# A change to a kernel

A Trainium2 kernel in raw Bass. Each change is traced through the code before it is run; then its result is given, and at the end why.

## The inputs

From the reference program:

~~~python
kernel_name = 'mk_gps_d2_gnn_r8_1b6e70'
~~~

The reference program's inputs, by name, type and shape:

~~~text
x: float32 [2500, 256]
src: int32 [42500]
dst: int32 [42500]
edge_type_8: int32 [42500]
L0_gnn_basis: float32 [4, 256, 256]
L0_gnn_comp: float32 [8, 4]
L0_gnn_loop_weight: float32 [256, 256]
L0_gnn_bias_param: float32 [256]
L0_mix_Wqkv: float32 [768, 256]
L0_mix_bqkv: float32 [768]
L0_mix_Wproj: float32 [256, 256]
L0_mix_bproj: float32 [256]
L0_mix_temperature: float32 [1, 8, 1, 1]
L0_ffn_gate_w: float32 [256, 8]
L0_ffn_gate_b: float32 [8]
L0_ffn_W1: float32 [8, 256, 512]
L0_ffn_b1: float32 [8, 512]
L0_ffn_W2: float32 [8, 512, 256]
L0_ffn_b2: float32 [8, 256]
L1_gnn_W: float32 [8, 256, 64]
L1_gnn_a: float32 [8, 128]
L1_gnn_Wo: float32 [512, 256]
L1_gnn_bo: float32 [256]
L1_mix_Wq: float32 [256, 256]
L1_mix_Wkv: float32 [512, 256]
L1_mix_Wproj: float32 [256, 256]
L1_mix_bproj: float32 [256]
L1_ffn_Wr: float32 [256, 8]
L1_ffn_br: float32 [8]
L1_ffn_W1: float32 [8, 256, 256]
L1_ffn_b1: float32 [8, 256]
L1_ffn_g1: float32 [8, 256]
L1_ffn_be1: float32 [8, 256]
L1_ffn_m1: float32 [8, 256]
L1_ffn_v1: float32 [8, 256]
L1_ffn_W2: float32 [8, 256, 256]
L1_ffn_b2: float32 [8, 256]
L1_ffn_g2: float32 [8, 256]
L1_ffn_be2: float32 [8, 256]
L1_ffn_m2: float32 [8, 256]
L1_ffn_v2: float32 [8, 256]
L1_ffn_Wo: float32 [8, 256, 256]
L1_ffn_bo: float32 [8, 256]
~~~

## The kernel

This version passes the check below. Parts that the changes do not touch are left out, as marked.

~~~python
from contextlib import ExitStack, contextmanager
import concourse.bass as bass
from concourse import mybir
F32 = mybir.dt.float32
F16 = mybir.dt.float16
I32 = mybir.dt.int32
ALU = mybir.AluOpType
ACT = mybir.ActivationFunctionType
AX = mybir.AxisListType.X
ds = bass.ds
P = 128
N = 2500
T = -(-N // P)
NP = T * P
LAST = N - (T - 1) * P
D = 256
K = D // P
E = 42500
EP, EC = 125, 340
assert EP * EC == E
# ... lines 21 to 27 stand in the diff
UN = 6
NSUP = (E + T * (SUP * P - 1)) // (SUP * P)
NSUP = -(-NSUP // UN) * UN
NSLOT = NSUP * SUP
# ... lines 32 to 39 left out
        self.eng, self.sem, self.base, self.k = eng, sem, 0, 0
    def inc(self, ins):
        ins.then_inc(self.sem, 1)
        self.k += 1
# ... lines 44 to 53 left out
        self.base, self.k = start + n * per, 0
# ... lines 55 to 59 left out
def tensors(nc, ctx):
    def sb(name, shape, dt=F32):
        return ctx.enter_context(nc.sbuf_tensor(name, shape, dt))
    def ps(name, shape, dt=F32):
        return ctx.enter_context(nc.psum_tensor(name, shape, dt))
    sems = []
    def sem(name):
        sems.append(nc.alloc_semaphore(name))
        return sems[-1]
    @ctx.callback
    def _():
        nc.clear_and_free_semaphores(sems)
        nc.all_engine_barrier()
    return sb, ps, sem
def layernorm_stats(dve, link, st, stats, mean, var, taken=False):
# ... lines 75 to 84 left out
    link(dve.scalar_tensor_tensor(out=s[:, :, 3], in0=s[:, :, 0], scalar=0.25, in1=s[:, :, 0], op0=ALU.mult, op1=ALU.mult))
    link(dve.tensor_tensor(var[:, :], var[:, :], s[:, :, 3], ALU.add))
XR = 4
MARK = 49152.0
# ... lines 89 to 96 stand in the diff
        src_i = sb("src_i", [EP, EC], I32)
        et_i = sb("et_i", [EP, EC], I32)
# ... lines 99 to 111 stand in the diff
        need_i = sb("need_i", [SPREAD, 1], I32)
        cum = sb("cum", [SPREAD, 1])
        base = sb("base", [SPREAD, 1])
        start_i = sb("start_i", [SPREAD, EC], I32)
        start_h = sb("start_h", [SPREAD, EC], F16)
        begun = sb("begun", [T, NSUP], F16)
        stats = sb("stats", [P, T * 6])
        mean = sb("mean", [P, T])
        sd = sb("sd", [P, T])
        rstd = sb("rstd", [P, T])
# ... lines 122 to 137 stand in the diff
        b_in = sem("b_in")
        basis_in = sem("basis_in")
# ... lines 140 to 146 left out
        xT_stored = [sem(f"xT_stored{r}") for r in range(XR)]
        lv_ready = sem("lv_ready")
        qk_ready = sem("qk_ready")
        lv_used = sem("lv_used")
        qk_used = sem("qk_used")
        loop_added = sem("loop_added")
        qk_added = sem("qk_added")
        dst_in = sem("dst_in")
        edges_in = sem("edges_in")
# ... lines 156 to 161 stand in the diff
        counted = sem("counted")
        need_ready = sem("need_ready")
        prefixed = sem("prefixed")
        begun_ready = sem("begun_ready")
        tiles_found = sem("tiles_found")
        tiles_taken = sem("tiles_taken")
# ... lines 168 to 175 stand in the diff
        def _(sp):
            def load_x(g):
# ... lines 178 to 180 left out
            sp.dma_start(dst_i[:, :], io["dst"].rearrange("(p c) -> p c", p=EP)).then_inc(dst_in, 16)
            sp.dma_start(w_lv[:, :, 0:D], io["L0_gnn_loop_weight"].rearrange("(k p) o -> p k o", p=P)).then_inc(w_in, 16)
            sp.dma_start(w_lv[:, :, D:], io["wqkv0"][:, 2 * D:].rearrange("(k p) o -> p k o", p=P)).then_inc(w_in, 16)
            sp.dma_start(w_qk[:, :, :], io["wqkv0"][:, 0:2 * D].rearrange("(k p) o -> p k o", p=P)).then_inc(w_in, 16)
            sp.dma_start(src_i[:, :], io["src"].rearrange("(p c) -> p c", p=EP)).then_inc(edges_in, 16)
            sp.dma_start(et_i[:, :], io["edge_type_8"].rearrange("(p c) -> p c", p=EP)).then_inc(edges_in, 16)
# ... lines 187 to 189 left out
            sp.dma_start(st.x[:, first * D:(T - 1) * D].rearrange("p (t d) -> p t d", d=D),
                         io["x"][first * P:(T - 1) * P, :].rearrange("(t p) d -> p t d", p=P)).then_inc(x_in[NG - 1], 16)
# ... lines 192 to 202 stand in the diff
                if XR <= t < 2 * XR:
                    sp.wait_ge(xT_stored[t - XR], 16)
# ... lines 205 to 211 stand in the diff
            pool.memset(st.ident[:, :], 0.0).then_inc(made, 1)
# ... lines 213 to 223 stand in the diff
            pool.affine_select(out=before[:, :], in_=before[:, :], compare_op=ALU.is_gt, fill=0.0,
                               base=0, pattern=[[1, P]], channel_multiplier=-1).then_inc(made, 1)
            pool.affine_select(out=tiles_before[:, 0:32], in_=tiles_before[:, 0:32], compare_op=ALU.is_gt, fill=0.0,
# ... lines 227 to 263 stand in the diff
                for t in range(lo, hi):
# ... lines 265 to 267 left out
                dve.wait_ge(dv, link.base + link.k)
# ... lines 269 to 284 left out
            link.inc(dve.tensor_scalar(dst_i[:, :], dst_i[:, :], P - 1, None, ALU.bitwise_and))
            link(dve.tensor_copy(e_tile[:, :], e_i[:, :]))
            for t in range(T):
                last = dve.tensor_scalar(hot[:, t], e_tile[:, :], float(t), None, ALU.is_equal)
                if t % GT == GT - 1:
                    last.then_inc(tile_hot_ready, 1)
# ... lines 291 to 301 stand in the diff
            count = p_c[0:SPREAD, 0:EC]
            dve.wait_ge(counted, 1)
            link(dve.tensor_reduce(tcount[:, :], count, AX, ALU.add))
            link(dve.tensor_scalar(need_i[:, :], tcount[:, :], float(SUP * P - 1), None, ALU.add))
            link(dve.tensor_scalar(need_i[:, :], need_i[:, :], 8, None, ALU.logical_shift_right))
            link(dve.tensor_copy(need[:, :], need_i[:, :]))
            dve.sem_inc(need_ready, 1)
# ... lines 309 to 331 left out
            for t in range(T):
# ... lines 333 to 337 left out
                dve.wait_ge(dv, link.base + link.k)
                dve.sem_inc(slots_taken, 1)
# ... lines 340 to 342 left out
                    done += 3
# ... lines 344 to 353 stand in the diff
                act.wait_ge(var_ready, n)
                nc.scalar.activation(sd[:, lo:hi], sd[:, lo:hi], ACT.Sqrt).then_inc(sd_ready, 1)
            def turned(t):
                act.wait_ge(transposed, t + 1)
                if t >= XR:
                    act.wait_ge(lv_ready, t - XR + 1)
                    act.wait_ge(qk_ready, t - XR + 1)
                    act.wait_ge(xT_stored[t % XR], 16 * (t // XR))
                nc.scalar.copy(xT[:, t % XR], p_x[:, t % 2, 0:D]).then_inc(xT_ready, 1)
# ... lines 363 to 380 left out
            for t in range(T):
# ... lines 382 to 390 left out
                nc.scalar.copy(v1_t[:, :, t * (DH + 1):t * (DH + 1) + DH], p_lv[:, t % 2, D:].rearrange("p (h e) -> p h e", h=H))
# ... lines 392 to 397 stand in the diff
            def turn(t):
# ... lines 399 to 418 left out
            def put(t):
# ... lines 420 to 425 left out
                pe.matmul(out, spread[:, t], start_h[:, :], start=False, stop=True).then_inc(slots_put, 1)
            turn(0)
            pe.wait_ge(w_in, 48)
            for t in range(T):
                if t == 1:
                    count()
                if t == PREFIX_AT:
# ... lines 433 to 439 stand in the diff
                if t + 1 < T:
                    turn(t + 1)
                pe.wait_ge(xT_ready, t + 1)
                for out, w, used, ready in ((p_lv, w_lv, lv_used, lv_ready), (p_qk, w_qk, qk_used, qk_ready)):
                    if t >= 2:
                        pe.wait_ge(used, t - 1)
# ... lines 446 to 566 stand in the diff
                for q in range(4):
# ... lines 568 to 584 stand in the diff
GR = BATCH // SUP
assert NSLOT % BATCH == 0 and GR == 2
# ... lines 587 to 593 left out
def mix0_and_gather(nc, io, st):
    RING = 6
    BF16 = mybir.dt.bfloat16
    with ExitStack() as ctx:
        sb, ps, sem = tensors(nc, ctx)
# ... lines 599 to 621 left out
        dv = sem("dv2")
# ... lines 623 to 648 left out
        block = ctx.enter_context(nc.Block())
# ... lines 650 to 662 left out
        def _(sp):
            sp.dma_start(st.w_p0[:, :, :], io["wproj0"].rearrange("(k p) o -> p k o", p=P)).then_inc(st.w_in0, 16)
            sp.dma_start(st.b_a0[:, :], io["L0_mix_bproj"].partition_broadcast(P)).then_inc(st.w_in0, 16)
            sp.dma_start(st.b_b0[:, :], io["L0_gnn_bias_param"].partition_broadcast(P)).then_inc(st.w_in0, 16)
            sp.dma_start(st.w_g0[:, :, :], io["L0_ffn_gate_w"].rearrange("(k p) o -> p k o", p=P)).then_inc(st.w_g0_in, 16)
            sp.dma_start(st.b_g0[:, :], io["L0_ffn_gate_b"].partition_broadcast(P)).then_inc(st.w_g0_in, 16)
        @block.gpsimd
        def _(pool):
            for s in range(NBATCH):
                r = s % RING
                if s >= RING:
                    pool.wait_ge(agg_done, GR * (s - RING + 1))
                for j in range(BATCH):
                    at = s * BATCH + j
                    pool.indirect_dma_start(rows[:, r, j], None, st.h_rows,
                                            bass.IndirectOffsetOnAxis(ap=st.row_rel[:, at:at + 1], axis=0)).then_inc(gathered[r], 16)
        @block.vector
        def _(dve):
# ... lines 681 to 685 left out
            scale = float(DH) ** 0.25
# ... lines 687 to 695 left out
            for k in range(3):
                part = slice(k * DH, (k + 1) * DH)
# ... lines 698 to 1003 left out
        sb, ps, sem = tensors(nc, ctx)
# ... lines 1005 to 1010 left out
        dv = sem("dv3")
# ... lines 1012 to 1016 left out
        block = ctx.enter_context(nc.Block())
# ... lines 1018 to 1080 left out
        sb, ps, sem = tensors(nc, ctx)
# ... lines 1082 to 1085 left out
        xT = sb("xT_m", [P, 2, 2 * D])
# ... lines 1087 to 1107 left out
        base = sb("base_m", [P, NE])
# ... lines 1109 to 1115 left out
        hi_hot = sb("hi_hot_m", [P, NCH, NBM])
# ... lines 1117 to 1119 left out
        after = sb("after_m", [1, NBM, NE])
# ... lines 1121 to 1127 left out
        dv = sem("dv_m")
        made = sem("made_m")
# ... lines 1130 to 1142 left out
        hot_ready = sem("hot_ready_m")
        inverted = sem("inverted_m")
        block = ctx.enter_context(nc.Block())
# ... lines 1146 to 1267 left out
        def _(act):
            act.wait_ge(var_ready, 1)
            nc.scalar.activation(sd[:, :], sd[:, :], ACT.Sqrt).then_inc(sd_ready, 1)
            for q in range(T // 2):
                act.wait_ge(transposed, q + 1)
                if q > 1:
                    act.wait_ge(gated, 2 * (q - 1))
                nc.scalar.copy(xT[:, q % 2], p_t[:, q % 2]).then_inc(xT_ready, 1)
            act.wait_ge(lg_ready, 1)
            nc.scalar.activation(lg[:, :, :], lg[:, :, :], ACT.Exp).then_inc(ex_ready, 1)
# ... lines 1278 to 1315 left out
        sb, ps, sem = tensors(nc, ctx)
        xg = sb("xg", [P, RX, D])
        xT = sb("xT_g", [P, 2, D])
# ... lines 1319 to 1323 left out
        p_h = ps("p_hg", [P, 2, 512])
# ... lines 1325 to 1329 left out
        h_ready = sem("h_ready_g")
        h_copied = sem("h_copied_g")
# ... lines 1332 to 1336 left out
        scattered = sem("scattered")
        block = ctx.enter_context(nc.Block())
# ... lines 1339 to 1345 left out
            def scatter(k):
                pool.wait_ge(y_scaled, k + 1)
                if k:
                    pool.wait_ge(scattered, 16 * k)
                pool.indirect_dma_start(st.x_acc, bass.IndirectOffsetOnAxis(ap=st.to_tok[:, k:k + 1], axis=0),
                                        yo[:, k % RY], None, compute_op=ALU.add).then_inc(scattered, 16)
# ... lines 1352 to 1358 left out
        def _(sp):
            sp.wait_ge(scattered, 16 * NBM)
            for g in range(NBLK):
                sp.dma_start(st.x[:, g * BT * D:(g + 1) * BT * D].rearrange("p (t d) -> p t d", d=D),
                             st.x_acc[g * BT * P:(g + 1) * BT * P, :].rearrange("(t p) d -> p t d", p=P)).then_inc(st.x_back[g], 16)
# ... lines 1364 to 1459 left out
        sb, ps, sem = tensors(nc, ctx)
# ... lines 1461 to 1465 left out
        xT = sb("xT1", [P, 2, D])
# ... lines 1467 to 1488 left out
        p_h = ps("p_h1", [P, 512])
        p_kv = ps("p_kv1", [P, 512])
        p_q = ps("p_q1", [P, 512])
        p_c = ps("p_c1", [P, 2, 512])
        w_in = sem("w_in1")
        dv = sem("dv_front1")
# ... lines 1495 to 1500 left out
        h_ready = sem("h_ready1")
        h_copied = sem("h_copied1")
# ... lines 1503 to 1515 left out
        spread = sem("spread1")
# ... lines 1517 to 1523 left out
        block = ctx.enter_context(nc.Block())
# ... lines 1525 to 1545 left out
        def _(pool):
            pool.memset(st.acc[:, :], 0.0).then_inc(acc_cleared, 1)
            pool.wait_ge(acc_cleared, 1)
# ... lines 1549 to 1731 left out
        sb, ps, sem = tensors(nc, ctx)
        rows = sb("rows_z", [P, RING, SUP, H])
        idx = sb("idx_z", [P, RING, SUP], I32)
# ... lines 1735 to 1738 left out
        idx_ready = sem("idx_ready_z")
# ... lines 1740 to 1744 left out
        dv = sem("dv_z")
        sum_ready = sem("sum_ready")
        ln_ready = sem("ln_ready")
        block = ctx.enter_context(nc.Block())
# ... lines 1749 to 1795 left out
        def _(act):
            wide = act.value_load(st.wide_flag[0:1, 0:1], min_val=0, max_val=1)
            with act.If(wide > 0):
                act.wait_ge(sum_ready, 1)
                nc.scalar.activation(zsum[:, :], zsum[:, :], ACT.Ln).then_inc(ln_ready, 1)
# ... lines 1801 to 1823 left out
        sb, ps, sem = tensors(nc, ctx)
# ... lines 1825 to 1837 left out
        dv = sem("dv_g")
# ... lines 1839 to 1852 left out
        block = ctx.enter_context(nc.Block())
        @block.gpsimd
        def _(pool):
            for s in range(NBATCH):
                r = s % RING
                if s >= RING:
                    pool.wait_ge(agg_done, GR * (s - RING + 1))
                for j in range(BATCH):
                    at = s * BATCH + j
                    pool.indirect_dma_start(rows[:, r, j], None, st.g_table,
                                            bass.IndirectOffsetOnAxis(ap=st.row_src[:, at:at + 1], axis=0)).then_inc(gathered[r], 16)
        @block.sync
        def _(sp):
            for s in range(NBATCH):
                if s >= NR:
                    sp.wait_ge(ohT_ready, s - NR + 1)
                if s == 8:
                    sp.dma_start(st.w_o1[:, :, :], io["L1_gnn_Wo"].rearrange("(k p) o -> p k o", p=P)).then_inc(st.w_in1, 16)
                    sp.dma_start(st.w_p1[:, :, :], io["wproj1"].rearrange("(k p) o -> p k o", p=P)).then_inc(st.w_in1, 16)
                    sp.dma_start(st.b_o1[:, :], io["L1_gnn_bo"].partition_broadcast(P)).then_inc(st.w_in1, 16)
                    sp.dma_start(st.b_p1[:, :], io["L1_mix_bproj"].partition_broadcast(P)).then_inc(st.w_in1, 16)
                sp.dma_start(where[:, s % NR], st.d_table[s * BATCH:(s + 1) * BATCH, :].partition_broadcast(P)).then_inc(where_in[s % NR], 16)
# ... lines 1875 to 2011 left out
        sb, ps, sem = tensors(nc, ctx)
        w_o, w_p, b_o, b_p = st.w_o1, st.w_p1, st.b_o1, st.b_p1
        den = sb("den", [P, T, H])
        on = sb("on", [P, 2, HF])
        onT = sb("onT", [P, 2, HF])
        d_m = sb("d_m", [P, 2, H])
        at = sb("at", [P, 2, D])
# ... lines 2019 to 2023 left out
        p_s = ps("p_so", [P, 2, 512])
        p_o = ps("p_oo", [P, 2, 512])
        w_in = st.w_in1
        dv = sem("dvo")
# ... lines 2028 to 2042 left out
        block = ctx.enter_context(nc.Block())
        @block.sync
        def _(sp):
            sp.dma_start(st.w_g[:, :, :], io["L1_ffn_Wr"].rearrange("(k p) o -> p k o", p=P)).then_inc(st.par_in, 16)
            sp.dma_start(st.b_g[:, :], io["L1_ffn_br"].partition_broadcast(P)).then_inc(st.par_in, 16)
            sp.dma_start(st.bo[:, :], io["L1_ffn_bo"]).then_inc(st.par_in, 16)
            for n in PARS:
                sp.dma_start(st.par[n][:, :], io["ffn_" + n]).then_inc(st.par_in, 16)
            for e in range(NE):
                for w, name in ((st.f1, "L1_ffn_W1"), (st.f2, "L1_ffn_W2"), (st.f3, "L1_ffn_Wo")):
                    sp.dma_start(w[:, e], io[name][e].rearrange("(k p) o -> p k o", p=P)).then_inc(st.ffn_w_in[e], 16)
# ... lines 2054 to 2197 left out
def ffn1(nc, io, st):
    with ExitStack() as ctx:
        sb, ps, sem = tensors(nc, ctx)
# ... lines 2201 to 2214 left out
        dv = sem("dv_ffn")
# ... lines 2216 to 2239 left out
        block = ctx.enter_context(nc.Block())
# ... lines 2241 to 2253 left out
        def _(sp):
            for g in range(NBLK - 1):
                sp.wait_ge(y_used, (NE + 1) * (g + 1))
                sp.dma_start(io["out"][g * BT * P:(g + 1) * BT * P, :].rearrange("(t p) d -> p t d", p=P),
                             st.x[:, g * BT * D:(g + 1) * BT * D].rearrange("p (t d) -> p t d", d=D)).then_inc(x_out, 16)
            for j in range(BT):
                t = (NBLK - 1) * BT + j
                r = rows(STEPS - 1, j)
                sp.wait_ge(x_end, j + 1)
                sp.dma_start(io["out"][t * P:t * P + r, :], st.x[0:r, t * D:(t + 1) * D]).then_inc(x_out, 16)
            sp.wait_ge(x_out, 16 * (NBLK - 1 + BT))
# ... lines 2265 to 2346 left out
        def _(act):
# ... lines 2348 to 2363 left out
            def relu1(n):
                for s in range(K):
                    c = (n % NE) * K + s
                    act.wait_ge(p1_ready, K * n + s + 1)
                    nc.scalar.activation(h1[:, n % 2, s, 0:cols(n)], p_1[:, s, 0:cols(n)], ACT.Relu, bias=par["b1"][:, c:c + 1],
                                         scale=par["g1"][:, c:c + 1]).then_inc(h1_ready, 1)
            def relu2(n):
                if n > 1:
                    act.wait_ge(y_ready, sum_of(n - 2) + 1)
                for s in range(K):
                    c = (n % NE) * K + s
                    act.wait_ge(p2_ready, K * n + s + 1)
                    nc.scalar.activation(h2[:, n % 2, s, 0:cols(n)], p_2[:, s, 0:cols(n)], ACT.Relu, bias=par["b2"][:, c:c + 1],
                                         scale=par["g2"][:, c:c + 1]).then_inc(h2_ready, 1)
# ... lines 2378 to 2396 left out
        def _(pe):
# ... lines 2398 to 2418 left out
            def first(n):
                e, at = n % NE, (n // NE) * BT * P
# ... lines 2421 to 2451 left out
            def bias(n):
# ... lines 2453 to 2456 left out
                for j in range(BT):
                    r, at = rows(n, j), ((n // NE) * BT + j) * P
# ... lines 2459 to 2495 left out
def program(nc, io):
    with ExitStack() as ctx:
        st = Store()
        def sb(name, shape, dt=F32):
            return ctx.enter_context(nc.sbuf_tensor(name, shape, dt))
        st.x = sb("x", [P, T * D])
        st.ident = sb("ident", [P, P])
        st.iota = sb("iota", [P, P])
        st.w_g0 = sb("w_g0", [P, K, 8])
        st.b_g0 = sb("b_g0", [P, 8])
        st.w_in0 = ctx.enter_context(nc.semaphore("w_in0"))
        st.w_g0_in = ctx.enter_context(nc.semaphore("w_g0_in"))
        st.rowmask = sb("rowmask", [P, 1])
        st.stats = sb("x_stats", [P, T * 6])
        st.row_rel = sb("row_rel", [P, NSLOT], I32)
        st.row_src = sb("row_src", [P, NSLOT + 2 * SUP], I32)
        st.dloc = sb("dloc", [P, NSLOT + 2 * SUP])
        st.tile_of = sb("tile_of", [1, NSUP + 2], I32)
        st.h_table = nc.dram_tensor("h_table", (NP, R * D), F32).ap()
        st.h_rows = st.h_table.rearrange("n (r d) -> (n r) d", r=R)
        with ExitStack() as layer0:
            st.qk = layer0.enter_context(nc.sbuf_tensor("qk", [P, 2 * H * T * DH], F32))[:, :]
            st.v1 = layer0.enter_context(nc.sbuf_tensor("v1", [P, H * T * (DH + 1)], F32))[:, :]
# ... lines 2519 to 2538 stand in the diff
            mix0_and_gather(nc, io, st)
            out0(nc, io, st)
        st.moe_w_in = ctx.enter_context(nc.semaphore("moe_w_in"))
        st.x_back = [ctx.enter_context(nc.semaphore(f"x_back{g}")) for g in range(NBLK)]
        st.xn_table = nc.dram_tensor("xn_table", (NP, D), F32).ap()
        st.x_acc = nc.dram_tensor("x_acc", (NP + P, D), F32).ap()
# ... lines 2545 to 2555 left out
        st.g_table = nc.dram_tensor("g_table", (NP, ROW1), F32).ap()
        st.d_table = nc.dram_tensor("d_table", (NSLOT, P), mybir.dt.bfloat16).ap()
        st.z_table = nc.dram_tensor("z_table", (NP, H), F32).ap()
        with ExitStack() as gat:
# ... lines 2560 to 2562 left out
            st.wide_flag = gat.enter_context(nc.sbuf_tensor("wide_flag", [P, 1], I32))
# ... lines 2564 to 2606 left out
    io, fed = {}, {}
# ... lines 2608 to 2610 left out
        io[name] = nc.dram_tensor(f"in_{name}", a.shape, _mybir.dt.from_np(a.dtype), kind="ExternalInput").ap()
# ... lines 2612 to 2615 left out
~~~

## The check

Each version is built for the chip and then run in the instruction-level simulator with its race detector on. The run must end, and the outputs must be finite and agree with the reference within bounds. A version can fail by a data race, a semaphore race, a deadlock, NaN or inf, wrong values, a read of memory that it has not written, or a refusal by the build. The simulator fills memory that was never written with NaN and refuses most reads of bytes that still belong to an earlier tile. The race detector takes semaphore waits and drains, with what follows from them, as order. Queue order serves between TensorE's matmuls and transposes, except in the row-tile case below; on another engine it does not order a compute instruction's write after an earlier compute instruction's read, whatever the distance. It also counts as data races, when nothing orders them, two engines on one PSUM bank and 32-partition quadrant, reads included; two matmuls from different row tiles of one tiling mode into one bank and quadrant; and two Pool instructions in which different Q7 cores both read or both write the same 16 partitions, the cores being counted from each operand's start partition. A wait on an engine's compute instruction covers its earlier compute instructions. Most reads of SBUF or PSUM bytes last written under another tensor's name are refused, padding included.

## Change 1, to the kernel above

~~~diff
--- before.py
+++ after.py
@@ -21,7 +21,9 @@
 R = 8
 NB = 4
 CB = EC // T
-CW = CB + CB % 2
+PC = 9
+PW = PC + PC % 2
+SC = CB - PC
 H = 8
 DH = D // H
 SUP = 2
@@ -89,8 +91,9 @@
 SPREAD = 32 + T
 CQ = T - 1
 PREFIX_AT = 3
+SQ_AT = 12
 TILES_AT = 5
-def slots_and_dense(nc, io, st):
+def slots_and_front(nc, io, st):
     with ExitStack() as ctx:
         sb, ps, sem = tensors(nc, ctx)
         dst_i = sb("dst_i", [EP, EC], I32)
@@ -99,13 +102,27 @@
         e_a = sb("e_a", [EP, EC])
         e_i = sb("e_i", [EP, EC], I32)
         e_tile = sb("e_tile", [EP, EC], F16)
-        hot = sb("hot", [EP, T, EC], F16)
+        rec_f = sb("rec_f", [EP, EC])
+        idx = sb("idx", [EP, EC], I32)
+        wide_hot = sb("wide_hot", [EP, T * EC], F16)
+        hot = wide_hot[:, :].rearrange("p (t c) -> p t c", t=T)
+        hi_hot = wide_hot[:, 0:2 * PC * NSLOT].rearrange("p (u j s) -> p u j s", u=2, j=PC)
+        lo_rec = sb("lo_rec", [EP, 2, 2, P, PW], F16)
+        zero = sb("zero", [P, P], F16)
+        v_f = sb("v_f", [P, NSLOT])
+        v_i = sb("v_i", [P, NSLOT], I32)
+        v_j = sb("v_j", [P, NSLOT], I32)
+        ok_f = sb("ok_f", [P, NSLOT])
+        sq = sb("sq", [P, 2 * D])
+        cvec = sb("cvec", [P, 2 * H])
+        gvec = sb("gvec", [P, 2 * H])
         pos = sb("pos", [EP, EC])
         col_at = sb("col_at", [EP, CQ + SPREAD], F16)
         before = sb("before", [P, P], F16)
         tiles_before = sb("tiles_before", [P, SPREAD])
         ones_e = sb("ones_e", [SPREAD, EC], F16)
         spread = sb("spread", [SPREAD, T, EP], F16)
+        spread_t = sb("spread_t", [SPREAD, T])
         scan = sb("scan", [SPREAD, EC])
         tcount = sb("tcount", [SPREAD, 1])
         need = sb("need", [SPREAD, 1])
@@ -122,16 +139,20 @@
         xn = sb("xn", [P, 3, D])
         xT = sb("xT", [P, XR, D])
         loop_p = sb("loop_p", [P, 2, D])
-        basis = sb("basis", [P, NB, K, D])
+        h_out = sb("h_out", [P, 2, R * D])
+        basis = h_out[:, 0].rearrange("p (b k o) -> p b k o", b=NB, k=K)
+        w_lv = h_out[:, 1, 0:K * 2 * D].rearrange("p (k o) -> p k o", k=K)
+        w_qk = h_out[:, 1, K * 2 * D:].rearrange("p (k o) -> p k o", k=K)
         comp = sb("comp", [P, R * NB])
-        w_lv = sb("w_lv", [P, K, 2 * D])
-        w_qk = sb("w_qk", [P, K, 2 * D])
+        b_v = sb("b_v", [P, D])
         b_qk = sb("b_qk", [P, 2 * D])
         p_c = ps("p_c", [P, 512])
         p_s = ps("p_s", [P, 512])
+        p_rec = (p_c, p_s)
         p_x = ps("p_x", [P, 2, 512])
         p_lv = ps("p_lv", [P, 2, 512])
         p_qk = ps("p_qk", [P, 2, 512])
+        p_h = (p_lv[:, 0], p_lv[:, 1], p_qk[:, 0], p_qk[:, 1])
         x_cleared = sem("x_cleared")
         x_in = [sem(f"x_in{g}") for g in range(NG)]
         w_in = sem("w_in")
@@ -156,6 +177,7 @@
         made = sem("made")
         consts = sem("consts")
         spread_made = sem("spread_made")
+        spread_copied = sem("spread_copied")
         v1_made = sem("v1_made")
         dv = sem("dv")
         tile_hot_ready = sem("tile_hot_ready")
@@ -168,8 +190,25 @@
         start_ready = sem("start_ready")
         slots_put = sem("slots_put")
         slots_taken = sem("slots_taken")
+        w_rel_ready = sem("w_rel_ready")
+        idx_ready = sem("idx_ready")
+        table_cleared = sem("table_cleared")
+        scattered = [sem(f"rec_scattered{r}") for r in range(4)]
+        table_in = sem("table_in")
+        v_added = sem("v_added")
+        zeroed = sem("zeroed")
+        xT_in = st.xT_in
+        ss_ready = sem("ss_ready")
+        nrm_ready = sem("nrm_ready")
+        h_ready = sem("h_ready")
+        h_copied = sem("h_copied")
+        h_stored = [sem(f"h_stored{u}") for u in range(2)]
+        hot_ready = sem("hot_ready")
+        hot_used = sem("hot_used")
+        rec_ready = sem("rec_ready")
         block = ctx.enter_context(nc.Block())
         NCONST = 13
+        scattered_columns = [(t, j) for t in range(T) for j in range(SC)]
         qk_t = st.qk.rearrange("p (g n) -> p g n", g=2 * H)
         v1_t = st.v1.rearrange("p (h n) -> p h n", h=H)
         @block.sync
@@ -192,11 +231,13 @@
             sp.wait_ge(x_cleared, 1)
             sp.dma_start(st.x[0:LAST, (T - 1) * D:T * D], io["x"][(T - 1) * P:N, :]).then_inc(x_in[NG - 1], 16)
             sp.dma_start(b_qk[:, :], io["L0_mix_bqkv"][0:2 * D].partition_broadcast(P)).then_inc(b_in, 16)
+            sp.dma_start(b_v[:, :], io["L0_mix_bqkv"][2 * D:].partition_broadcast(P)).then_inc(b_in, 16)
             for b in range(NB):
                 sp.dma_start(basis[:, b], io["L0_gnn_basis"][b].rearrange("(k p) o -> p k o", p=P)).then_inc(basis_in, 16)
             sp.dma_start(comp[:, :], io["L0_gnn_comp"].rearrange("r b -> (r b)").partition_broadcast(P)).then_inc(basis_in, 16)
             sp.dma_start(st.temp[:, :], io["temp0"].partition_broadcast(P)).then_inc(basis_in, 16)
-            sp.dma_start(st.b_v[:, :], io["L0_mix_bqkv"][2 * D:].partition_broadcast(P)).then_inc(st.b_v_in, 16)
+            sp.wait_ge(zeroed, 2)
+            sp.dma_start(st.slot_table, v_f[:, :]).then_inc(table_cleared, 16)
             for t in range(T):
                 sp.wait_ge(xT_ready, t + 1)
                 sp.dma_start(st.xT_table[t * P:(t + 1) * P, :], xT[:, t % XR]).then_inc(xT_stored[t % XR], 16)
@@ -205,7 +246,20 @@
                     sp.dma_start(st.xT_f[:, t - XR], st.xT_table[(t - XR) * P:(t - XR + 1) * P, :]).then_inc(st.xT_in[t - XR], 16)
             for r in range(XR):
                 sp.wait_ge(xT_stored[r], 16 * (T // XR))
-            sp.wait_ge(basis_in, 16 * (NB + 2))
+            def load(t):
+                sp.wait_ge(h_ready, 4 * (t - XR + 1))
+                sp.dma_start(st.xT_f[:, t % XR], st.xT_table[t * P:(t + 1) * P, :]).then_inc(xT_in[t % XR], 16)
+            for t in range(T):
+                sp.wait_ge(h_copied, 4 * (t + 1))
+                sp.dma_start(st.h_table[t * P:(t + 1) * P, :], h_out[:, t % 2]).then_inc(h_stored[t % 2], 16)
+                if t + XR < T:
+                    load(t + XR)
+                if t == T - 2:
+                    for r in range(4):
+                        sp.wait_ge(scattered[r], 16 * (T * SC // 4))
+                    sp.dma_start(v_f[:, :], st.slot_table).then_inc(table_in, 16)
+            for u in range(2):
+                sp.wait_ge(h_stored[u], 16 * (T // 2))
         @block.gpsimd
         def _(pool):
             pool.memset(st.x[:, (T - 1) * D:T * D], 0.0).then_inc(x_cleared, 1)
@@ -213,11 +267,16 @@
             pool.memset(before[:, :], 1.0).then_inc(made, 1)
             pool.memset(tiles_before[:, :], 1.0).then_inc(made, 1)
             pool.memset(st.rowmask[:, :], 1.0).then_inc(made, 1)
-            pool.memset(spread[:, :, :], 0.0).then_inc(made, 1)
+            pool.memset(spread_t[:, :], 0.0).then_inc(made, 1)
             pool.memset(col_at[:, :], 0.0).then_inc(made, 1)
             pool.wait_ge(made, 6)
             pool.affine_select(out=st.ident[:, :], in_=st.ident[:, :], compare_op=ALU.not_equal, fill=1.0,
                                base=0, pattern=[[-1, P]], channel_multiplier=1).then_inc(consts, 1)
+            pool.affine_select(out=spread_t[:, :], in_=spread_t[:, :], compare_op=ALU.not_equal, fill=1.0,
+                               base=0, pattern=[[-1, T]], channel_multiplier=1).then_inc(made, 1)
+            pool.wait_ge(made, 7)
+            pool.affine_select(out=spread_t[:, :], in_=spread_t[:, :], compare_op=ALU.not_equal, fill=float(SUP * P),
+                               base=-32, pattern=[[-1, T]], channel_multiplier=1).then_inc(spread_made, 1)
             pool.memset(v1_t.rearrange("p h (t e) -> p h t e", t=T)[:, :, :, DH:DH + 1], 1.0).then_inc(v1_made, 1)
             pool.memset(col_at[:, CQ:CQ + 1], 1.0).then_inc(consts, 1)
             pool.memset(col_at[:, CQ + 32:CQ + 33], 1.0).then_inc(consts, 1)
@@ -227,37 +286,48 @@
                                base=0, pattern=[[1, 32]], channel_multiplier=-1).then_inc(consts, 1)
             pool.affine_select(out=tiles_before[:, 32:], in_=tiles_before[:, 32:], compare_op=ALU.is_gt, fill=0.0,
                                base=0, pattern=[[1, SPREAD - 32]], channel_multiplier=-1).then_inc(consts, 1)
-            pool.wait_ge(made, 7)
+            pool.wait_ge(made, 8)
             pool.affine_select(out=before[:, :], in_=before[:, :], compare_op=ALU.not_equal, fill=MARK,
                                base=0, pattern=[[-1, P]], channel_multiplier=1).then_inc(consts, 1)
             pool.iota(st.iota_s[:, :], pattern=[[1, NSLOT]], base=0, channel_multiplier=0, allow_small_or_imprecise_dtypes=True).then_inc(consts, 1)
             pool.memset(ones_e[:, :], 1.0).then_inc(consts, 1)
-            pool.affine_select(out=spread[:, :, :], in_=spread[:, :, :], compare_op=ALU.not_equal, fill=1.0,
-                               base=0, pattern=[[-1, T], [0, EP]], channel_multiplier=1).then_inc(made, 1)
-            pool.wait_ge(made, 8)
-            pool.affine_select(out=spread[:, :, :], in_=spread[:, :, :], compare_op=ALU.not_equal, fill=float(SUP * P),
-                               base=-32, pattern=[[-1, T], [0, EP]], channel_multiplier=1).then_inc(spread_made, 1)
             pool.affine_select(out=st.rowmask[:, :], in_=st.rowmask[:, :], compare_op=ALU.is_gt, fill=0.0,
                                base=LAST, pattern=[[0, 1]], channel_multiplier=-1).then_inc(consts, 1)
             pool.iota(st.iota[:, :], pattern=[[1, P]], base=0, channel_multiplier=0, allow_small_or_imprecise_dtypes=True).then_inc(consts, 1)
             pool.memset(st.dloc[:, NSLOT:], -1.0).then_inc(consts, 1)
             pool.memset(st.row_src[:, NSLOT:], 0).then_inc(consts, 1)
             pool.memset(st.tile_of[:, NSUP:], 0).then_inc(consts, 1)
-            pool.memset(st.slot_lo[:, :, CB:], 0.0)
-            pool.memset(st.rec_hi[:, :, CB:], 0.0)
-            pool.memset(st.rec_lo[:, :, CB:], 0.0)
-            pool.iota(st.iota_h[:, :, :], pattern=[[1, P], [0, CW]], base=0, channel_multiplier=0, allow_small_or_imprecise_dtypes=True)
-            pool.wait_ge(b_in, 16)
+            pool.memset(st.slot_lo[:, :, PC:], 0.0).then_inc(zeroed, 1)
+            pool.memset(st.rec_hi[:, :, PC:], 0.0).then_inc(zeroed, 1)
+            pool.memset(st.rec_lo[:, :, PC:], 0.0).then_inc(zeroed, 1)
+            def scatter(n):
+                t, j = scattered_columns[n]
+                at = t * CB + PC + j
+                pool.indirect_dma_start(st.slot_cells, bass.IndirectOffsetOnAxis(ap=idx[:, at:at + 1], axis=0),
+                                        rec_f[:, at:at + 1], None).then_inc(scattered[n % 4], 16)
+            pool.wait_ge(b_in, 32)
             for t in range(T):
+                if t == 4:
+                    pool.iota(st.iota_h[:, :, :], pattern=[[1, P], [0, PW]], base=0, channel_multiplier=0, allow_small_or_imprecise_dtypes=True).then_inc(zeroed, 1)
                 pool.wait_ge(lv_used, t + 1)
                 x = st.x[:, t * D:(t + 1) * D]
                 pool.tensor_tensor(x, x, loop_p[:, t % 2], ALU.add).then_inc(loop_added, 1)
+                v = v1_t[:, :, t * (DH + 1):t * (DH + 1) + DH]
+                pool.tensor_tensor(v, v, b_v[:, :].rearrange("p (h e) -> p h e", h=H), ALU.add).then_inc(v_added, 1)
                 pool.wait_ge(qk_used, t + 1)
                 part = qk_t[:, :, t * DH:(t + 1) * DH]
                 pool.tensor_tensor(part, part, b_qk[:, :].rearrange("p (g e) -> p g e", g=2 * H), ALU.add).then_inc(qk_added, 1)
+            pool.wait_ge(table_cleared, 16)
+            pool.wait_ge(idx_ready, 1)
+            for n in range(T * SC):
+                scatter(n)
         @block.vector
         def _(dve):
             link = Link(dve, dv)
+            dve.memset(zero[:, :], 0.0).then_inc(zeroed, 1)
+            dve.memset(v_f[:, :], 0.0).then_inc(zeroed, 1)
+            dve.wait_ge(spread_made, 1)
+            dve.tensor_copy(spread[:, :, :], spread_t[:, :].unsqueeze(2).broadcast_to([SPREAD, T, EP])).then_inc(spread_copied, 1)
             def norm(lo, hi):
                 s = stats[:, lo * 6:hi * 6].rearrange("p (t c) -> p t c", c=6)
                 m, v = mean[:, lo:hi], sd[:, lo:hi]
@@ -291,11 +361,12 @@
             dve.wait_ge(edges_in, 32)
             link(dve.tensor_scalar(e_a[:, :], src_i[:, :], float(R * P), 1.0, ALU.mult, ALU.add))
             link(dve.scalar_tensor_tensor(out=e_a[:, :], in0=et_i[:, :], scalar=float(P), in1=e_a[:, :], op0=ALU.mult, op1=ALU.add))
+            link.inc(dve.tensor_tensor(rec_f[:, :], e_a[:, :], dst_i[:, :], ALU.add))
             link(dve.tensor_tensor(e_i[:, :], e_a[:, :], dst_i[:, :], ALU.add))
             link.inc(dve.tensor_scalar(src_i[:, :], e_i[:, :], 11, None, ALU.logical_shift_right))
             link(dve.tensor_scalar(et_i[:, :], e_i[:, :], 2047, None, ALU.bitwise_and))
-            link.inc(dve.tensor_copy(st.rec_hi[:, :, 0:CB], src_i[:, :].rearrange("p (t c) -> p t c", t=T)))
-            link.inc(dve.tensor_copy(st.rec_lo[:, :, 0:CB], et_i[:, :].rearrange("p (t c) -> p t c", t=T)))
+            link.inc(dve.tensor_copy(st.rec_hi[:, :, 0:PC], src_i[:, :].rearrange("p (t c) -> p t c", t=T)[:, :, 0:PC]))
+            link.inc(dve.tensor_copy(st.rec_lo[:, :, 0:PC], et_i[:, :].rearrange("p (t c) -> p t c", t=T)[:, :, 0:PC]))
             norm(GT, T)
             scaled(GT, T, 2)
             dve.wait_ge(consts, NCONST)
@@ -344,10 +415,68 @@
             link(dve.tensor_scalar(dst_i[:, :], pos[:, :], -MARK, None, ALU.add))
             link.inc(dve.tensor_scalar(src_i[:, :], dst_i[:, :], 7, None, ALU.logical_shift_right))
             link(dve.tensor_scalar(et_i[:, :], dst_i[:, :], P - 1, None, ALU.bitwise_and))
+            link.inc(dve.scalar_tensor_tensor(out=idx[:, :], in0=et_i[:, :], scalar=float(NSLOT), in1=src_i[:, :], op0=ALU.mult, op1=ALU.add))
             link.inc(dve.tensor_copy(st.slot_hi[:, :], src_i[:, :]))
-            link(dve.tensor_copy(st.slot_lo[:, :, 0:CB], et_i[:, :].rearrange("p (t c) -> p t c", t=T)))
+            link(dve.tensor_copy(st.slot_lo[:, :, 0:PC], et_i[:, :].rearrange("p (t c) -> p t c", t=T)[:, :, 0:PC]))
+            dve.sem_inc(idx_ready, 1)
             for n in range(done, R * NB):
                 relation(n)
+            dve.sem_inc(w_rel_ready, 1)
+            dve.wait_ge(zeroed, 6)
+            def hots(g, u):
+                if g >= 2:
+                    dve.wait_ge(hot_used, g - 1)
+                wide = [EP, P, PW]
+                link(dve.tensor_tensor(lo_rec[:, u, 1], st.iota_h[:, :, :], st.slot_lo[:, g:g + 1, :].broadcast_to(wide), ALU.is_equal))
+                link(dve.tensor_tensor(lo_rec[:, u, 0], lo_rec[:, u, 1], st.rec_hi[:, g:g + 1, :].broadcast_to(wide), ALU.mult))
+                link.inc(dve.tensor_tensor(lo_rec[:, u, 1], lo_rec[:, u, 1], st.rec_lo[:, g:g + 1, :].broadcast_to(wide), ALU.mult))
+                for j in range(PC):
+                    last = dve.tensor_scalar(hi_hot[:, u, j], st.iota_s[0:EP, :], st.slot_hi[:, g * CB + j:g * CB + j + 1], None, ALU.is_equal)
+                last.then_inc(hot_ready, 1)
+            sq_t = sq[:, :].rearrange("p (g e) -> p g e", g=2 * H)
+            def squares(t):
+                dve.wait_ge(qk_added, t + 1)
+                part = qk_t[:, :, t * DH:(t + 1) * DH]
+                link(dve.tensor_tensor(sq_t, part, part, ALU.mult))
+                link(dve.tensor_reduce(st.nrm[:, :].rearrange("p (g t) -> p g t", g=2 * H)[:, :, t:t + 1], sq_t, AX, ALU.add))
+            def lengths():
+                dve.wait_ge(v_added, T)
+                tail = v1_t[:, :, (T - 1) * (DH + 1):T * (DH + 1)]
+                link(dve.tensor_scalar(tail, tail, st.rowmask[:, 0:1], None, ALU.mult))
+                dve.sem_inc(ss_ready, 1)
+                scale = float(DH) ** 0.25
+                link.inc(dve.memset(cvec[:, 0:H], scale))
+                link.inc(dve.memset(cvec[:, H:], 1.0))
+                link.inc(dve.memset(gvec[:, H:], scale))
+                link(dve.tensor_scalar(gvec[:, 0:H], st.temp[:, :], scale * scale, None, ALU.mult))
+            def factors():
+                dve.wait_ge(nrm_ready, 1)
+                nrm3 = st.nrm[:, :].rearrange("p (g t) -> p g t", g=2 * H)
+                link(dve.tensor_tensor(nrm3, nrm3, cvec[:, :].unsqueeze(2).broadcast_to([P, 2 * H, T]), ALU.mult))
+                link(dve.tensor_scalar(st.nrm[:, :], st.nrm[:, :], 1e-12, None, ALU.max))
+                link(dve.reciprocal(st.nrm[:, :], st.nrm[:, :]))
+                link(dve.tensor_tensor(nrm3, nrm3, gvec[:, :].unsqueeze(2).broadcast_to([P, 2 * H, T]), ALU.mult))
+            for t in range(T):
+                hots(t, t % 2)
+                if 2 * t < T:
+                    squares(2 * t)
+                    squares(2 * t + 1)
+                if t == SQ_AT - 1:
+                    lengths()
+                if t == SQ_AT + 2:
+                    factors()
+            dve.wait_ge(table_in, 16)
+            dve.wait_ge(rec_ready, 1)
+            link(dve.scalar_tensor_tensor(out=v_f[:, :], in0=p_rec[0][:, 0:NSLOT], scalar=2048.0, in1=v_f[:, :], op0=ALU.mult, op1=ALU.add))
+            link(dve.scalar_tensor_tensor(out=v_f[:, :], in0=p_rec[1][:, 0:NSLOT], scalar=-1.0, in1=v_f[:, :], op0=ALU.add, op1=ALU.add))
+            link.inc(dve.tensor_scalar(ok_f[:, :], v_f[:, :], 0.0, None, ALU.is_ge))
+            link(dve.tensor_scalar(v_i[:, :], v_f[:, :], 0.0, None, ALU.max))
+            link.inc(dve.tensor_scalar(st.row_rel[:, 0:NSLOT], v_i[:, :], 7, None, ALU.logical_shift_right))
+            link.inc(dve.tensor_scalar(st.row_src[:, 0:NSLOT], v_i[:, :], 10, None, ALU.logical_shift_right))
+            link(dve.tensor_scalar(v_j[:, :], v_i[:, :], P - 1, None, ALU.bitwise_and))
+            link(dve.tensor_copy(v_f[:, :], v_j[:, :]))
+            link(dve.scalar_tensor_tensor(out=v_f[:, :], in0=v_f[:, :], scalar=1.0, in1=ok_f[:, :], op0=ALU.add, op1=ALU.mult))
+            link(dve.tensor_scalar(st.dloc[:, 0:NSLOT], v_f[:, :], -1.0, None, ALU.add))
         @block.scalar
         def _(act):
             def deviation(lo, hi, n):
@@ -392,6 +521,17 @@
                 nc.scalar.copy(loop_p[:, t % 2], p_lv[:, t % 2, 0:D]).then_inc(lv_used, 1)
                 act.wait_ge(qk_ready, t + 1)
                 nc.scalar.copy(qk_t[:, :, t * DH:(t + 1) * DH], p_qk[:, t % 2].rearrange("p (g e) -> p g e", g=2 * H)).then_inc(qk_used, 1)
+            for t in range(T):
+                if t >= 2:
+                    act.wait_ge(h_stored[t % 2], 16 * (t // 2))
+                if t == 0:
+                    act.wait_ge(w_rel_ready, 1)
+                for q in range(4):
+                    act.wait_ge(h_ready, 4 * t + q + 1)
+                    nc.scalar.copy(h_out[:, t % 2, q * 512:(q + 1) * 512], p_h[q]).then_inc(h_copied, 1)
+                if t == SQ_AT:
+                    act.wait_ge(ss_ready, 1)
+                    nc.scalar.activation(st.nrm[:, :], st.nrm[:, :], ACT.Sqrt).then_inc(nrm_ready, 1)
         @block.tensor
         def _(pe):
             pe.wait_ge(consts, 1)
@@ -433,7 +573,7 @@
                     prefix()
                 if t == TILES_AT:
                     tiles()
-                    pe.wait_ge(spread_made, 1)
+                    pe.wait_ge(spread_copied, 1)
                 if TILES_AT <= t < TILES_AT + T // 2:
                     put(2 * (t - TILES_AT))
                     put(2 * (t - TILES_AT) + 1)
@@ -446,121 +586,13 @@
                     for k in range(K):
                         last = pe.matmul(out[:, t % 2], xT[:, t % XR, k * P:(k + 1) * P], w[:, k], start=k == 0, stop=k == K - 1)
                     last.then_inc(ready, 1)
-def front0(nc, io, st):
-    with ExitStack() as ctx:
-        sb, ps, sem = tensors(nc, ctx)
-        lo_rec = sb("lo_rec", [EP, 2, 2, P, CW], F16)
-        hi_hot = sb("hi_hot", [EP, 2, CB, NSLOT], F16)
-        zero = sb("zero", [P, P], F16)
-        v_f = sb("v_f", [P, NSLOT])
-        v_i = sb("v_i", [P, NSLOT], I32)
-        v_j = sb("v_j", [P, NSLOT], I32)
-        ok_f = sb("ok_f", [P, NSLOT])
-        xT = st.xT_f
-        h_out = sb("h_out", [P, 2, R * D])
-        sq = sb("sq", [P, 2 * D])
-        cvec = sb("cvec", [P, 2 * H])
-        gvec = sb("gvec", [P, 2 * H])
-        p_h = ps("p_h", [P, 4, 512])
-        p_rec = ps("p_rec", [P, 2, 512])
-        dv = sem("dv1")
-        xT_in = st.xT_in
-        zeroed = sem("zeroed")
-        ss_ready = sem("ss_ready")
-        nrm_ready = sem("nrm_ready")
-        h_ready = sem("h_ready")
-        h_copied = sem("h_copied")
-        h_stored = [sem(f"h_stored{u}") for u in range(2)]
-        hot_ready = sem("hot_ready")
-        hot_used = sem("hot_used")
-        rec_ready = sem("rec_ready")
-        v_added = sem("v_added")
-        block = ctx.enter_context(nc.Block())
-        qk_t = st.qk.rearrange("p (g n) -> p g n", g=2 * H)
-        v1_t = st.v1.rearrange("p (h n) -> p h n", h=H)
-        @block.sync
-        def _(sp):
-            def load(t):
-                sp.wait_ge(h_ready, 4 * (t - XR + 1))
-                sp.dma_start(xT[:, t % XR], st.xT_table[t * P:(t + 1) * P, :]).then_inc(xT_in[t % XR], 16)
-            for t in range(T):
-                sp.wait_ge(h_copied, 4 * (t + 1))
-                sp.dma_start(st.h_table[t * P:(t + 1) * P, :], h_out[:, t % 2]).then_inc(h_stored[t % 2], 16)
-                if t + XR < T:
-                    load(t + XR)
-            for u in range(2):
-                sp.wait_ge(h_stored[u], 16 * (T // 2))
-        @block.gpsimd
-        def _(pool):
-            pool.wait_ge(st.b_v_in, 16)
-            for t in range(T):
-                v = v1_t[:, :, t * (DH + 1):t * (DH + 1) + DH]
-                pool.tensor_tensor(v, v, st.b_v[:, :].rearrange("p (h e) -> p h e", h=H), ALU.add).then_inc(v_added, 1)
-        @block.vector
-        def _(dve):
-            link = Link(dve, dv)
-            dve.memset(zero[:, :], 0.0).then_inc(zeroed, 1)
-            def hots(g, u):
-                if g >= 2:
-                    dve.wait_ge(hot_used, g - 1)
-                wide = [EP, P, CW]
-                link(dve.tensor_tensor(lo_rec[:, u, 1], st.iota_h[:, :, :], st.slot_lo[:, g:g + 1, :].broadcast_to(wide), ALU.is_equal))
-                link(dve.tensor_tensor(lo_rec[:, u, 0], lo_rec[:, u, 1], st.rec_hi[:, g:g + 1, :].broadcast_to(wide), ALU.mult))
-                link.inc(dve.tensor_tensor(lo_rec[:, u, 1], lo_rec[:, u, 1], st.rec_lo[:, g:g + 1, :].broadcast_to(wide), ALU.mult))
-                for j in range(CB):
-                    last = dve.tensor_scalar(hi_hot[:, u, j], st.iota_s[0:EP, :], st.slot_hi[:, g * CB + j:g * CB + j + 1], None, ALU.is_equal)
-                last.then_inc(hot_ready, 1)
-            sq_t = sq[:, :].rearrange("p (g e) -> p g e", g=2 * H)
-            def squares(t):
-                part = qk_t[:, :, t * DH:(t + 1) * DH]
-                link(dve.tensor_tensor(sq_t, part, part, ALU.mult))
-                link(dve.tensor_reduce(st.nrm[:, :].rearrange("p (g t) -> p g t", g=2 * H)[:, :, t:t + 1], sq_t, AX, ALU.add))
-            for t in range(T):
-                hots(t, t % 2)
-                if t:
-                    squares(t - 1)
-            squares(T - 1)
-            dve.wait_ge(v_added, T)
-            tail = v1_t[:, :, (T - 1) * (DH + 1):T * (DH + 1)]
-            link(dve.tensor_scalar(tail, tail, st.rowmask[:, 0:1], None, ALU.mult))
-            dve.sem_inc(ss_ready, 1)
-            scale = float(DH) ** 0.25
-            link.inc(dve.memset(cvec[:, 0:H], scale))
-            link.inc(dve.memset(cvec[:, H:], 1.0))
-            link.inc(dve.memset(gvec[:, H:], scale))
-            link(dve.tensor_scalar(gvec[:, 0:H], st.temp[:, :], scale * scale, None, ALU.mult))
-            dve.wait_ge(nrm_ready, 1)
-            nrm3 = st.nrm[:, :].rearrange("p (g t) -> p g t", g=2 * H)
-            link(dve.tensor_tensor(nrm3, nrm3, cvec[:, :].unsqueeze(2).broadcast_to([P, 2 * H, T]), ALU.mult))
-            link(dve.tensor_scalar(st.nrm[:, :], st.nrm[:, :], 1e-12, None, ALU.max))
-            link(dve.reciprocal(st.nrm[:, :], st.nrm[:, :]))
-            link(dve.tensor_tensor(nrm3, nrm3, gvec[:, :].unsqueeze(2).broadcast_to([P, 2 * H, T]), ALU.mult))
-            dve.wait_ge(rec_ready, 1)
-            link(dve.tensor_scalar(v_f[:, :], p_rec[:, 0, 0:NSLOT], 2048.0, -1.0, ALU.mult, ALU.add))
-            link(dve.tensor_tensor(v_f[:, :], v_f[:, :], p_rec[:, 1, 0:NSLOT], ALU.add))
-            link.inc(dve.tensor_scalar(ok_f[:, :], v_f[:, :], 0.0, None, ALU.is_ge))
-            link(dve.tensor_scalar(v_i[:, :], v_f[:, :], 0.0, None, ALU.max))
-            link.inc(dve.tensor_scalar(st.row_rel[:, 0:NSLOT], v_i[:, :], 7, None, ALU.logical_shift_right))
-            link.inc(dve.tensor_scalar(st.row_src[:, 0:NSLOT], v_i[:, :], 10, None, ALU.logical_shift_right))
-            link(dve.tensor_scalar(v_j[:, :], v_i[:, :], P - 1, None, ALU.bitwise_and))
-            link(dve.tensor_copy(v_f[:, :], v_j[:, :]))
-            link(dve.scalar_tensor_tensor(out=v_f[:, :], in0=v_f[:, :], scalar=1.0, in1=ok_f[:, :], op0=ALU.add, op1=ALU.mult))
-            link(dve.tensor_scalar(st.dloc[:, 0:NSLOT], v_f[:, :], -1.0, None, ALU.add))
-        @block.scalar
-        def _(act):
-            for t in range(T):
-                if t >= 2:
-                    act.wait_ge(h_stored[t % 2], 16 * (t // 2))
-                for q in range(4):
-                    act.wait_ge(h_ready, 4 * t + q + 1)
-                    nc.scalar.copy(h_out[:, t % 2, q * 512:(q + 1) * 512], p_h[:, q]).then_inc(h_copied, 1)
-            act.wait_ge(ss_ready, 1)
-            nc.scalar.activation(st.nrm[:, :], st.nrm[:, :], ACT.Sqrt).then_inc(nrm_ready, 1)
-        @block.tensor
-        def _(pe):
-            pe.wait_ge(zeroed, 1)
+            pe.wait_ge(zeroed, 6)
+            pe.wait_ge(slots_taken, T)
             for h in range(2):
-                pe.matmul(p_rec[:, h, 0:NSLOT], zero[0:EP, :], st.iota_s[0:EP, :], start=True, stop=False, skip_group_check=True)
+                pe.matmul(p_rec[h][:, 0:NSLOT], zero[0:EP, :], st.iota_s[0:EP, :], start=True, stop=False, skip_group_check=True)
+            pe.wait_ge(w_rel_ready, 1)
+            pe.wait_ge(lv_used, T)
+            pe.wait_ge(qk_used, T)
             for t in range(T):
                 u = t % 2
                 pe.wait_ge(xT_in[t % XR], 16 * (t // XR + 1))
@@ -568,17 +600,17 @@
                     if t:
                         pe.wait_ge(h_copied, 4 * (t - 1) + q + 1)
                     for k in range(K):
-                        last = pe.matmul(p_h[:, q], xT[:, t % XR, k * P:(k + 1) * P], st.w_rel[:, k, q * 512:(q + 1) * 512],
+                        last = pe.matmul(p_h[q], st.xT_f[:, t % XR, k * P:(k + 1) * P], st.w_rel[:, k, q * 512:(q + 1) * 512],
                                          start=k == 0, stop=k == K - 1)
                     last.then_inc(h_ready, 1)
                 pe.wait_ge(hot_ready, t + 1)
-                for j in range(CB):
+                for j in range(PC):
                     for h in range(2):
-                        last = pe.matmul(p_rec[:, h, 0:NSLOT], lo_rec[:, u, h, :, j], hi_hot[:, u, j],
+                        last = pe.matmul(p_rec[h][:, 0:NSLOT], lo_rec[:, u, h, :, j], hi_hot[:, u, j],
                                          start=False, stop=False, skip_group_check=True)
                 last.then_inc(hot_used, 1)
             for h in range(2):
-                last = pe.matmul(p_rec[:, h, 0:NSLOT], zero[0:EP, :], st.iota_s[0:EP, :], start=False, stop=True, skip_group_check=True)
+                last = pe.matmul(p_rec[h][:, 0:NSLOT], zero[0:EP, :], st.iota_s[0:EP, :], start=False, stop=True, skip_group_check=True)
             last.then_inc(rec_ready, 1)
 BATCH = 4
 NBATCH = NSLOT // BATCH
@@ -2519,20 +2551,20 @@
             st.nrm = layer0.enter_context(nc.sbuf_tensor("nrm", [P, 2 * H * T], F32))
             with ExitStack() as edges:
                 st.slot_hi = edges.enter_context(nc.sbuf_tensor("slot_hi", [EP, EC], F32))
-                st.slot_lo = edges.enter_context(nc.sbuf_tensor("slot_lo", [EP, T, CW], F16))
-                st.rec_hi = edges.enter_context(nc.sbuf_tensor("rec_hi", [EP, T, CW], F16))
-                st.rec_lo = edges.enter_context(nc.sbuf_tensor("rec_lo", [EP, T, CW], F16))
+                st.slot_lo = edges.enter_context(nc.sbuf_tensor("slot_lo", [EP, T, PW], F16))
+                st.rec_hi = edges.enter_context(nc.sbuf_tensor("rec_hi", [EP, T, PW], F16))
+                st.rec_lo = edges.enter_context(nc.sbuf_tensor("rec_lo", [EP, T, PW], F16))
                 st.iota_s = edges.enter_context(nc.sbuf_tensor("iota_s", [P, NSLOT], F16))
-                st.iota_h = edges.enter_context(nc.sbuf_tensor("iota_h", [EP, P, CW], F16))
+                st.iota_h = edges.enter_context(nc.sbuf_tensor("iota_h", [EP, P, PW], F16))
                 st.w_rel = edges.enter_context(nc.sbuf_tensor("w_rel", [P, K, R * D], F32))
                 st.temp = edges.enter_context(nc.sbuf_tensor("temp", [P, H], F32))
-                st.b_v = edges.enter_context(nc.sbuf_tensor("b_v", [P, D], F32))
-                st.b_v_in = ctx.enter_context(nc.semaphore("b_v_in"))
+                slot_table = nc.dram_tensor("slot_table", (P * NSLOT, 1), F32).ap()
+                st.slot_cells = slot_table
+                st.slot_table = slot_table.rearrange("(p s) o -> p (s o)", p=P)
                 st.xT_table = nc.dram_tensor("xT_table", (NP, D), F32).ap()
                 st.xT_f = edges.enter_context(nc.sbuf_tensor("xT_f", [P, XR, D], F32))
                 st.xT_in = [ctx.enter_context(nc.semaphore(f"xT_in{r}")) for r in range(XR)]
-                slots_and_dense(nc, io, st)
-                front0(nc, io, st)
+                slots_and_front(nc, io, st)
             st.w_p0 = layer0.enter_context(nc.sbuf_tensor("w_p0", [P, K, D], F32))
             st.b_a0 = layer0.enter_context(nc.sbuf_tensor("b_a0", [P, D], F32))
             st.b_b0 = layer0.enter_context(nc.sbuf_tensor("b_b0", [P, D], F32))
~~~

### Trace

1. Hunks in order.
   - Constants: `CW` goes; `PC = 9`, `PW = 10`, `SC = CB - PC` arrive. CB = 340 // 20 = 17, so SC = 8.
   - `slots_and_front` merges two functions. `hot` and `hi_hot` become views of `wide_hot`. `rec_f`, `idx`, `lo_rec`, `zero`, `v_*`, `spread_t` and others are new here.
   - `basis`, `w_lv`, `w_qk` become views of `h_out`. `p_rec` reuses `p_c`, `p_s`; `p_h` reuses `p_lv`, `p_qk`.
   - Semaphores: `spread_copied`, `w_rel_ready`, `idx_ready`, `table_cleared`, `scattered[4]`, `table_in`; `zeroed` now serves several engines.
   - SP: loads `b_v`, clears `slot_table`, stores `h_table`, reads the table back.
   - Pool: builds `spread_t`, zeroes pads, adds `b_v`, scatters columns.
   - DVE: expands `spread`, makes `rec_f` and `idx`, builds the one-hots, computes the norms and decodes `v_f`.
   - ACT copies `p_h` and does the square root. PE runs the dense and record matmuls.
   - `program`: DRAM `slot_table`, smaller edge tensors, one call.

2. Views. NSUP = (42500 + 20·255) // 256 = 47600 // 256 = 185, rounded up to 186; NSLOT = 372. `hi_hot` needs 2·9·372 = 6696 elements of the 6800 in `wide_hot`. `basis` is 4·2·256 = 2048 elements, exactly one half of `h_out`; `w_lv` and `w_qk` take 1024 each of the other half. All views keep one tensor name, so the rule on foreign names is not met.

3. Space, in bytes per partition. Persistent plus layer 0 is about 90,700: `x` 20,480, `qk` 40,960, `v1` 21,120, `nrm` 1,280, the rest small. The edge scope is about 26,400, with `w_rel` 16,384. The merged function is about 83,500: `h_out` 16,384, `wide_hot` 13,600, `lo_rec` 10,240, `spread` 5,000, and so on. The total is near 200,500 against about 208 KiB (212,992), leaving about 12 KB. PSUM: 1+1+2+2+2 = 8 banks. Both fit.

4. Does the first write of `h_out` overtake readers of the weights? Half 0 holds `basis`, read by DVE's `relation`; ACT waits `w_rel_ready` at t = 0, and PE waits it too. Half 1 is written at t = 1 after `h_ready` 5. Those PE matmuls come after the last `w_lv`/`w_qk` matmuls, and MATMULs complete in program order, as the Trainium skill's TensorE page states. At t = 2 ACT waits `h_stored[0]` 16, and at t = 19 `h_stored[1]` 144. Closed.

5. PSUM reuse. `pe.wait_ge(slots_taken, T)` precedes the `p_rec` clear, so the last `p_c`/`p_s` reads behind those increments are finished. The first `p_h` write has `lv_used` 20 and `qk_used` 20 before it. `lv_used` sits on the second ACT copy from `p_lv`, and the wait covers the earlier `v1_t` copy. Later trips use `h_copied` 4·(t−1)+q+1. `stop=False` groups begin with one start per bank, and the two banks differ. No collision.

6. `spread`. Pool's `spread_t` reaches `made` 7, then the second select increments `spread_made`; DVE waits for that and copies to F16 (1 and 256 exact). PE waits `spread_copied` before `put`. `before`'s first select makes `made` 8, and `pool.wait_ge(made, 8)` follows it. All `made` increments printed are Pool's, in one queue.

7. Numbers. `rec_f` = src·1024 + type·128 + local dst + 1, below 2^24. `idx` = low·372 + high, matching `"(p s) o -> p (s o)"`. A scattered slot has zero in PSUM, and a dense slot has zero in the table. The decode adds 2048·hi, then lo − 1. An empty slot gives −1, then `ok_f` 0 and `dloc` −1. Sound.

8. Scatter. 20·8 = 160 DMAs over four semaphores give 40·16 = 640 each; SP waits exactly `16 * (T * SC // 4)` = 640 on every one. Pool waits `idx_ready`, which follows the `link` after `idx` and `rec_f`. Cells are distinct, one slot per edge. Whether the detector resolves dynamic cell indices is not shown.

9. Deadlock round the norms. `lengths()` at DVE t = 11 needs `v_added` 20, which Pool produces from `b_in`, `lv_used` and `qk_used`, before any scatter. ACT at t = 12 needs `ss_ready`, set at t = 11. DVE at t = 14 runs `hots(14)`, needing `hot_used` 13, then `factors()`. PE at t = 12 needs `h_copied` up to 48 and `hot_ready` 13, all produced earlier. `squares` ends at t = 9 with tile 19. SP's scatter wait at t = 18 depends on Pool, which needs `table_cleared` from before SP's loops. No cycle in the printed lines.

10. `zeroed`. Its increments: DVE `memset(zero)` and `memset(v_f)` give 2; Pool's `memset(st.slot_lo...)`, `rec_hi`, `rec_lo` give 3; Pool's `iota_h` at t = 4 gives 1. The total is 6, so the DVE and PE waits for 6 need every one.

11. SP, however, has `sp.wait_ge(zeroed, 2)` and then `sp.dma_start(st.slot_table, v_f[:, :])`. Which two increments can meet it? Values from Pool alone reach 2 after the `slot_lo` and `rec_hi` memsets. One DVE and one Pool increment also suffice.

12. Is Pool held behind DVE's `memset(v_f)`? Before those pad memsets the printed Pool lines wait only on `made`, all raised by Pool itself. The `b_in` and `lv_used` waits come after them. Nothing there comes from DVE.

13. Is SP held behind DVE by another line? The nearest printed wait before the clear is `x_cleared`, raised by Pool. `xT_ready`, which depends on DVE through the norm, comes only after the clear. Lines 178–180 and 187–189 are left out, but they stand in the load section. No printed line orders `memset(v_f)` before the read of `v_f`.

14. On the likely timeline the DVE memsets are its first two instructions, so the values would come out zero. The order still rests on timing: the wait for 2 can be satisfied by increments of either engine. The architecture page of the Trainium skill says engines run in parallel and are ordered only through semaphores. This fits the semaphore-race description exactly; an unordered read of `v_f` is its consequence.

15. Remaining: `b_in` now totals 32 and Pool waits 32. `xT_in` waits 16·(t//4+1), each reload after `h_ready`, one load per slot at a time. The final read of `v_f` follows `table_in` 16. None adds a fault.

16. Weighing. The build should accept the kernel and no deadlock shows. The one fault found is the partial wait on `zeroed`, shared by two unordered engines. The forecast is that the run is reported for a semaphore race at SP's wait for 2. A data race on `v_f` is the second possibility.

Verdict before the run: it fails with a semaphore race (chance of passing: 10 in 100).

### Result

The version failed with a semaphore race.

~~~text
SemaphoreRace: SP (I-74) waits for semaphore $159 zeroed >= 2, which can be met by DVE (I-832) (incremented it to 1), DVE (I-833) (incremented it to 2) and also by Pool (I-243) (incremented it to 3), Pool (I-244) (incremented it to 4), Pool (I-245) (incremented it to 5): on hardware the wait may pass after either.
~~~

## Trying a fix

Steps 10 to 14 found it: I-832 and I-833 are DVE's memsets of `zero` and `v_f`, I-243 to I-245 Pool's three pad memsets, and I-74 is `sp.wait_ge(zeroed, 2)`. A repair must give the `v_f` memset its own semaphore; the full-count waits then drop to 5.

~~~diff
--- before.py
+++ after.py
@@ -196,4 +196,5 @@
         scattered = [sem(f"rec_scattered{r}") for r in range(4)]
         table_in = sem("table_in")
+        v_cleared = sem("v_cleared")
         v_added = sem("v_added")
         zeroed = sem("zeroed")
@@ -237,5 +238,5 @@
             sp.dma_start(comp[:, :], io["L0_gnn_comp"].rearrange("r b -> (r b)").partition_broadcast(P)).then_inc(basis_in, 16)
             sp.dma_start(st.temp[:, :], io["temp0"].partition_broadcast(P)).then_inc(basis_in, 16)
-            sp.wait_ge(zeroed, 2)
+            sp.wait_ge(v_cleared, 1)
             sp.dma_start(st.slot_table, v_f[:, :]).then_inc(table_cleared, 16)
             for t in range(T):
@@ -326,5 +327,5 @@
             link = Link(dve, dv)
             dve.memset(zero[:, :], 0.0).then_inc(zeroed, 1)
-            dve.memset(v_f[:, :], 0.0).then_inc(zeroed, 1)
+            dve.memset(v_f[:, :], 0.0).then_inc(v_cleared, 1)
             dve.wait_ge(spread_made, 1)
             dve.tensor_copy(spread[:, :, :], spread_t[:, :].unsqueeze(2).broadcast_to([SPREAD, T, EP])).then_inc(spread_copied, 1)
@@ -423,5 +424,5 @@
                 relation(n)
             dve.sem_inc(w_rel_ready, 1)
-            dve.wait_ge(zeroed, 6)
+            dve.wait_ge(zeroed, 5)
             def hots(g, u):
                 if g >= 2:
@@ -587,5 +588,5 @@
                         last = pe.matmul(out[:, t % 2], xT[:, t % XR, k * P:(k + 1) * P], w[:, k], start=k == 0, stop=k == K - 1)
                     last.then_inc(ready, 1)
-            pe.wait_ge(zeroed, 6)
+            pe.wait_ge(zeroed, 5)
             pe.wait_ge(slots_taken, T)
             for h in range(2):
~~~

Only DVE's `v_f` memset raises `v_cleared`, so SP's wait for 1 has one source. `zeroed` keeps one increment from `zero`, three from the pads and one from `iota_h`, five in all, and both waits need every one. One more semaphore and no memory is added. The first fault may have hidden another: the scatters write dynamic cells of one table with no waits between them, and left-out lines guard `relation` and `hot`. A pass is somewhat more likely than not. Chance of passing: 66 in 100.

The patched version passed the check.

The run confirms that the wait for 1 and both waits for 5 pass, and that no second fault stops the simulated run; the patched version was not run on a chip. It cures the fault: the clear of `slot_table` now follows the memset of `v_f`. It adds no needless order. The "must" in the forecast is too strong: by the rule on counts, moving Pool's four increments of `zeroed` to a semaphore of their own would also leave SP's wait for 2 one source. That left-out lines guard `relation` and `hot` was the forecast's guess.

## Why change 1 failed

A wait for a count is sound where each increment that it does not count is ordered after the wait, or after the increments that it does count. The message applies this rule to `zeroed`; the pad increments on Pool are ordered after neither. The waits for the full total were safe, since they leave no increment out.

The architecture page of the Trainium skill says that engines synchronize only through semaphores, so on a chip the DMA could copy unwritten `v_f` into `slot_table`; not run. Before the change `zeroed` had one increment, from DVE, its PE wait asked for 1, and the pad memsets raised nothing.

The trace in hindsight. Steps 10 to 14 decided it, and they hold. Step 4 rested on the left-out body of `relation`, and step 13 on left-out SP load lines; the message agrees with step 13. The pass of the patched version shows that the check reports nothing on the scatters of step 8, but not whether the detector resolves their dynamic cell indices. It bears out the space and deadlock forecasts of steps 3 and 9. The data race on `v_f` that step 16 held possible is the same missing order; the patched version does not have it.

To carry over. When merged code makes one semaphore count increments from more than one engine, check each wait below the full total: it is sound where each increment that it does not count is ordered after the wait, or after the increments that it does count.
